# A change to a kernel

A Trainium2 kernel in raw Bass. Each change is traced through the code before it is run; then its result is given, and at the end why.

## The kernel

This version passes the check below. Parts that the changes do not touch are left out, as marked.

~~~python
from contextlib import ExitStack
import concourse.bass as bass
from concourse import mybir
ALU = mybir.AluOpType
ACT = mybir.ActivationFunctionType
F32 = mybir.dt.float32
F16 = mybir.dt.float16
I32 = mybir.dt.int32
U32 = mybir.dt.uint32
AX = mybir.AxisListType
RMAX = bass.bass_isa.ReduceOp.max
P = 128
TOP = 14
EXPONENT = 0x7F800000
TINY = 2.0 ** -100
LN_SCALE = 2.0 ** 10
# ... lines 17 to 22 stand in the diff
        self.eng, self.sem, self.per, self.n = eng, sem, per, 0
        self.base = call * per + start
    def step(self, instruction):
        instruction.then_inc(self.sem, 1)
        self.n += 1
        assert self.n <= self.per
    def wait(self):
        self.eng.wait_ge(self.sem, self.base + self.n)
    def link(self, instruction):
        self.step(instruction)
        self.wait()
# ... lines 34 to 39 left out
def cutter(arena):
    off = [0]
    def take(shape, dtype, at=None):
        n = 1
        for s in shape:
            n *= s
        words = n * (2 if dtype == F16 else 4) // 4
        a = off[0] if at is None else at
        if at is None:
            off[0] += words
        assert a + words <= arena.shape[1], (a + words, arena.shape)
        v = arena[:, a:a + words]
        if dtype != F32:
            v = v.bitcast(dtype)
        names = "abcdef"[:len(shape)]
        if len(shape) > 1:
            v = v.rearrange(f"p ({' '.join(names)}) -> p {' '.join(names)}",
                            **{names[i]: shape[i] for i in range(1, len(shape))})
        return v
    return take, off
class ExpertWeights:
    CH = 8
    SK = 6
    def __init__(self, nc, st, arena, at, w1, b1, w2):
        def sem(name):
            return st.enter_context(nc.semaphore(name))
        self.w1, self.b1, self.w2 = w1, b1, w2
        self.E, self.D, self.F = E, D, F = w1.shape
        self.KD, self.KF = D // P, F // P
        take, _ = cutter(arena[:, at:])
        self.w1s = take([2, self.KD * F], F16)
        self.w2s = None
        self.raw = take([self.KD * F], F32)
        self.b1n, self.b1T = take([P], F32), take([P], F32)
        self.mw, self.mw4, self.mb = take([1], F32), take([4], F32), take([1], F32)
        self.wp2, self.s1, self.s2, self.inv1, self.inv2, self.hb, self.hp2, self.sh = (
            take([1], F32) for _ in range(8))
        self.en = take([E], F32)
        self.b1_loaded, self.b1_turned, self.en_made, self.init = (
            sem(s) for s in ("b1_loaded", "b1_turned", "en_made", "init3"))
        self.raw_loaded = [sem(f"raw_loaded_{c}") for c in range(4)]
        self.mx_step, self.mx_all, self.s_step, self.s_hi, self.s_lo = (
            sem(s) for s in ("wmx_step", "wmx_all", "s_step", "s_hi", "s_lo"))
        self.pool_passed = sem("pool_passed_w")
    def load(self, sp, e, second):
        D, F, KF = self.D, self.F, self.KF
        for c in range(4):
            if second:
                src = self.w2[bass.ds(e, 1), c * (F // 4):(c + 1) * (F // 4), :]\
                    .rearrange("o (j p) d -> p (o j) d", p=P)
                dst = self.raw.rearrange("p (j d) -> p j d", d=D)[:, c * (KF // 4):(c + 1) * (KF // 4), :]
            else:
                src = self.w1[bass.ds(e, 1), c * P:(c + 1) * P, :].rearrange("o p f -> (o p) f")
                dst = self.raw[:, c * F:(c + 1) * F]
            sp.dma_start(dst, src).then_inc(self.raw_loaded[c], 16)
    def reduce_max(self, pool, u):
        pool.wait_ge(self.mx_step, 5 * (u + 1))
        apart(pool, self.pool_passed)
        pool.partition_all_reduce(self.mw, self.mw, P, RMAX).then_inc(self.mx_all, 1)
    def max_part(self, dve, u, c):
# ... lines 100 to 103 left out
        s.step(dve.tensor_reduce(self.mw4[:, c:c + 1], self.raw[:, c * n:(c + 1) * n], AX.X, ALU.max,
                                 apply_absolute_value=True))
# ... lines 106 to 108 left out
    def scales(self, dve, u, second):
        s = Steps(dve, self.s_step, u, self.SK)
        mw, wp2, hp2, hb = self.mw, self.wp2, self.hp2, self.hb
        dve.wait_ge(self.mx_all, u + 1)
        s.link(dve.tensor_scalar(mw, mw, TINY, None, ALU.max))
        s.link(dve.tensor_scalar(wp2.bitcast(I32), mw.bitcast(I32), EXPONENT, None, ALU.bitwise_and))
        if second:
            s.step(dve.tensor_scalar(self.s2.bitcast(I32), wp2.bitcast(I32), -1, float((254 + TOP) << 23),
                                     ALU.mult, ALU.add))
            s.link(dve.tensor_scalar(self.inv2, wp2, hp2[:, 0:1], 2.0 ** (-2 * TOP), ALU.mult, ALU.mult))
            s.n += 2
            dve.sem_inc(self.s_step, 2)
        else:
            s.step(dve.tensor_scalar(self.s1.bitcast(I32), wp2.bitcast(I32), -1, float((254 + TOP) << 23),
                                     ALU.mult, ALU.add))
            s.link(dve.scalar_tensor_tensor(out=hb, in0=mw, scalar=float(self.D), in1=self.mb, op0=ALU.mult,
                                            op1=ALU.add))
            s.link(dve.tensor_scalar(hp2.bitcast(I32), hb.bitcast(I32), EXPONENT, None, ALU.bitwise_and))
            dve.tensor_scalar(self.inv1, wp2, 2.0 ** -TOP / LN_SCALE, None, ALU.mult)
            s.link(dve.tensor_scalar(self.sh.bitcast(I32), hp2.bitcast(I32), -1, float((254 + TOP) << 23),
                                     ALU.mult, ALU.add))
    def split(self, second):
        return (self.w2s, self.s2) if second else (self.w1s, self.s1)
    def high_part(self, act, u, c, second):
# ... lines 133 to 136 left out
        act.mul(w[:, 0, c * n:(c + 1) * n], self.raw[:, c * n:(c + 1) * n], sc[:, 0:1]).then_inc(self.s_hi, 1)
    def low_part(self, dve, u, c, second):
        n = self.KD * self.F // self.CH
        w, sc = self.split(second)
        dve.wait_ge(self.s_hi, self.CH * u + c + 1)
# ... lines 142 to 148 stand in the diff
    IB = 256
    NB = NI // IB
# ... lines 151 to 168 stand in the diff
    Mb = take([2, IB], F32)
    L = take([2, IB], F32)
# ... lines 171 to 178 stand in the diff
    hq = take([KD, IB], F32)
    ch = take([2, 2, D], F16, at)
    feat = take([2, 2, KD, IB], F16)
    e32 = take([KD, IB], F32)
    w1b = take([D], F32)
# ... lines 184 to 187 left out
    ew, ewt = take([NI // P], F32), take([QT], F32)
# ... lines 189 to 199 left out
    hc, wtot, cinv_g, cscale_g = hc_out["hc"], hc_out["wtot"], hc_out["ctx_inv"], hc_out["ctx_scale"]
# ... lines 201 to 206 left out
    with ExitStack() as st:
        def sem(name):
            return st.enter_context(nc.semaphore(name))
        const_loaded, made, tail_zero, tail_loaded, setup = (sem(s) for s in (
# ... lines 211 to 214 left out
        ctx_loaded = [sem(f"ctx_loaded_{g}") for g in range(GROUPS)]
        g_step, g_all, q_all = (sem(s) for s in ("g_step", "g_all", "q_all"))
        c_hi, c_lo, c_kept, ct_done, ct_act, ct_dve = (sem(s) for s in (
            "c_hi", "c_lo", "c_kept", "ct_done", "ct_act", "ct_dve"))
        x_loaded, ln_step, ln_sd, ln_hi, ln_t, et_ready, et_out, q_step, q_hi = (sem(s) for s in (
            "x_loaded", "ln_step", "ln_sd", "ln_hi", "ln_t", "et_ready", "et_out", "q_step", "q_hi"))
        qk_done, scores_ready, max_done, sub_done, exp_done, hi_done, p_ready, slot_free, av_done = (
            sem(s) for s in ("qk_done", "scores_ready", "max_done", "sub_done", "exp_done",
                             "hi_done", "p_ready", "slot_free", "av_done"))
        merge_done, mT_done, dg_step, mb_done, mb_ready, lsum_done, acc_step = (sem(s) for s in (
            "merge_done", "mT_done", "dg_step", "mb_done", "mb_ready", "lsum_done", "acc_step"))
        rows_blank = sem("rows_blank")
        f_hi, f_eh, f_lo, f_out = (sem(s) for s in ("f_hi", "f_eh", "f_lo", "f_out"))
        hc_step, hc_w, e_step = (sem(s) for s in ("hc_step", "hc_w", "e_step"))
        sp_passed, dve_passed = sem("sp_passed"), sem("dve_passed")
        block = st.enter_context(nc.Block())
        LK = 5 * QT + 2
        QK = QT * (KD + 2)
        ACK, HK, EK, DK = KD + 1, 5, 2 * KD, 2 * QT + 2
        @block.sync
        def _(sp):
            def load_x(b):
                sp.dma_start(xs, x[bass.ds(b * IB, IB), :].rearrange("(q p) d -> p q d", p=P))\
                    .then_inc(x_loaded, 16)
# ... lines 239 to 252 left out
            for g in range(GROUPS):
                sp.dma_start(raw[:, g * GT:(g + 1) * GT, :],
                             ctx[g * GT * P:(g + 1) * GT * P, :].rearrange("(j p) d -> p j d", p=P))\
                    .then_inc(ctx_loaded[g], 16)
                if g == 0:
                    with nc.allow_non_contiguous_dma("two columns of w_sim, once"):
                        for n in (1, 2):
                            sp.dma_start(wcol[:, n - 1, :], w_sim[n * D:(n + 1) * D].rearrange("(k p) -> p k", p=P))\
# ... lines 261 to 266 stand in the diff
            sp.dma_start(rows.rearrange("(t p) c -> p t c", p=P), bcast(blank, rows.shape[0] // P))\
                .then_inc(rows_blank, 16)
            for b in range(2):
                sp.wait_ge(ln_step, LK * (b + 1))
                load_x(b + 1)
                store_e(b)
            with sp.Fori(2, NB - 1) as b:
                sp.wait_ge(ln_step, LK * (b + 1))
                load_x(b + 1)
                store_e(b)
# ... lines 277 to 283 stand in the diff
        def _(pool):
            pool.memset(raw[:, JT - 1, :], 0.0).then_inc(tail_zero, 1)
            pool.memset(onesf, 1.0).then_inc(made, 1)
            pool.memset(identf, 0.0).then_inc(made, 1)
            pool.memset(pad, NEVER).then_inc(made, 1)
            pool.memset(zero, 0.0).then_inc(made, 1)
            pool.memset(lneps, LN_EPS / LN_SCALE ** 2).then_inc(made, 1)
            pool.memset(blank, 0.0).then_inc(made, 1)
            pool.wait_ge(made, 6)
            pool.iota(blank[:, D:D + 1].bitcast(U32), pattern=[[0, 1]], base=NI, channel_multiplier=0)\
                .then_inc(made, 1)
            pool.memset(pad[0:JR, :], 0.0).then_inc(made, 1)
            pool.affine_select(out=identf, in_=identf, compare_op=ALU.not_equal, fill=1.0, base=0,
                               pattern=[[-1, P]], channel_multiplier=1).then_inc(made, 1)
            pool.wait_ge(setup, 5)
# ... lines 299 to 304 stand in the diff
                s = Steps(dve, ln_step, b, LK)
                dve.wait_ge(x_loaded, 16 * b + 16)
                for q in range(QT):
                    s.step(dve.bn_stats(stats[:, q, :], xs[:, q, :]))
# ... lines 309 to 377 left out
            def subtract(a):
                dve.tensor_tensor(slot_of(a), slot_of(a), bcast(Mb[:, 0, :], 2), ALU.subtract)\
                   .then_inc(sub_done, 1)
            def low_and_sum(a, first):
                dve.wait_ge(hi_done, a + 1)
                pr = prob[:, bass.ds(a % 3, 1)].rearrange("p o s h i -> p (o s) h i")
                dve.scalar_tensor_tensor(out=pr[:, 1], in0=slot_of(a), scalar=P_SCALE, in1=pr[:, 0],
                                         op0=ALU.mult, op1=ALU.subtract).then_inc(p_ready, 1)
                if first:
                    dve.tensor_copy(L, slot_of(a)).then_inc(slot_free, 1)
                else:
                    dve.wait_ge(slot_free, SLOTS + a)
                    dve.tensor_tensor(L, L, slot_of(a), ALU.add).then_inc(slot_free, 1)
# ... lines 391 to 402 left out
            def take_acc(c):
                s = Steps(dve, acc_step, c, ACK)
                dve.wait_ge(lsum_done, c + 1)
                s.link(dve.reciprocal(R, psL))
                dve.wait_ge(av_done, NP * (c + 1) + 3)
                for k in range(KD):
                    s.step(dve.scalar_tensor_tensor(out=hq[:, k, :], in0=psA[:, k, :], scalar=1 / P_SCALE,
                                                    in1=R, op0=ALU.mult, op1=ALU.mult))
# ... lines 411 to 440 left out
            def pool_update(c):
                s = Steps(dve, hc_step, c, HK)
                s.n = 3
                dve.wait_ge(e_step, EK * (c + 1))
# ... lines 445 to 449 left out
            def iteration(b, first=False, last=False, norms=True):
# ... lines 451 to 469 left out
                for t in range(NP):
# ... lines 471 to 494 left out
                    if norms:
                        if t in (8, 11):
                            query(b + 1, (t - 8) // 3)
                        if t in (10, 12):
# ... lines 499 to 504 stand in the diff
            dve.memset(wtot, 0.0).then_inc(setup, 1)
            dve.wait_ge(made, 9)
            dve.tensor_copy(ident, identf).then_inc(setup, 1)
            dve.wait_ge(const_loaded, 64)
            dve.tensor_reduce(wmx, wcol, AX.X, ALU.max, apply_absolute_value=True).then_inc(setup, 1)
            norm_stats(0)
            s = Steps(dve, setup, 0, 11)
# ... lines 512 to 521 left out
            for g in range(GROUPS):
                dve.wait_ge(ctx_loaded[g], 16)
                dve.tensor_reduce(cmax[:, g * GT:(g + 1) * GT], raw[:, g * GT:(g + 1) * GT, :], AX.X, ALU.max,
                                  apply_absolute_value=True)
# ... lines 526 to 530 left out
            dve.tensor_reduce(cmax[:, JT - 1:JT], raw[:, JT - 1, :], AX.X, ALU.max,
                              apply_absolute_value=True).then_inc(setup, 1)
# ... lines 533 to 553 left out
            running_max(0, NP - 1)
# ... lines 555 to 557 left out
            iteration(1, first=True)
            with dve.Fori(2, NB - 1) as b:
# ... lines 560 to 566 stand in the diff
        @block.scalar
        def _(act):
# ... lines 569 to 580 left out
            def norm_sd(b):
                act.wait_ge(ln_step, LK * b + 2 * QT)
                act.activation(sd, mv[:, :, 1], ACT.Sqrt, bias=lneps[:, 0:1], scale=1 / LN_SCALE ** 2)\
                   .then_inc(ln_sd, 1)
            def norm_hi(b):
                for q in range(QT):
                    act.wait_ge(ln_step, LK * b + 2 * QT + 2 + q)
                    act.copy(eh[:, q, 0, :], xs[:, q, :]).then_inc(ln_hi, 1)
            def norm_turned(b, q, old):
                if old and q == 0:
                    act.wait_ge(et_out, 16 * (b - 1))
                    act.wait_ge(e_step, EK * (b - 1))
                et = eT[:, bass.ds(b % 2, 1)].rearrange("p o s k i -> p (o s k) i")
                act.wait_ge(ln_t, QT * b + q + 1)
                act.copy(et[:, :, q * P:(q + 1) * P], psE).then_inc(et_ready, 1)
            def query_hi(b, q, old):
                if old and q == 0:
                    act.wait_ge(qk_done, NP * b)
                act.wait_ge(q_step, QK * b + (KD + 2) * q + KD + 1)
                act.copy(qT[:, 0, :, q * P:(q + 1) * P], es).then_inc(q_hi, 1)
            def scores(b, t):
                n = b * NP + t
                act.wait_ge(qk_done, n + 1)
# ... lines 604 to 629 left out
            def iteration(b, first=False, last=False, norms=True):
# ... lines 631 to 646 left out
                act.activation(wrow, Mb[:, 1, :], ACT.Exp, bias=neg[:, 0:1], accum_out=ws).then_inc(hc_w, 1)
                for t in range(NP):
# ... lines 649 to 653 left out
                    if norms:
# ... lines 655 to 659 left out
                            norm_turned(b + 1, (t - 6) // 4, True)
                        if t in (9, 12):
# ... lines 662 to 667 stand in the diff
            norm_hi(0)
            for q in range(QT):
# ... lines 670 to 686 left out
            scores(0, NP - 1)
            for q in range(QT):
                query_hi(1, q, True)
            iteration(1, first=True)
            with act.Fori(2, NB - 1) as b:
# ... lines 692 to 697 stand in the diff
        @block.tensor
        def _(pe):
            def turn_e(b, q):
                pe.wait_ge(ln_step, LK * b + 3 * QT + 2 + q)
# ... lines 702 to 706 left out
                mm.then_inc(ln_t, 1)
# ... lines 708 to 716 left out
            def scores(b, t):
# ... lines 718 to 725 left out
                mm.then_inc(qk_done, 1)
# ... lines 727 to 737 left out
            def sums(c):
                pe.wait_ge(slot_free, SLOTS + NP * (c + 1))
# ... lines 740 to 795 left out
            iteration(1, first=True)
            with pe.Fori(2, NB - 1) as b:
                iteration(b)
# ... lines 799 to 836 stand in the diff
    lg, ex, gt = take([QT, E], F32), take([QT, E], F32), take([QT, E], F32)
    lm, lsum, lr = take([QT], F32), take([QT], F32), take([QT], F32)
    m8, ix = take([QT, 8], F32), take([QT, 8], U32)
    ixf = take([2, QT], F32)
    oh = take([2, QT, E], F32)
    mask = take([QT, E], F16)
    count = take([E], F32)
    base, pos, ohp = take([QT, E], F32), take([QT, E], F32), take([2, QT, E], F32)
    pk, kp, dst, away = (take([2, QT], F32) for _ in range(4))
    dsti = [take([2, QT], U32) for _ in range(2)]
    wk, wsum, wi = take([2, QT], F32), take([QT], F32), take([QT], F32)
# ... lines 848 to 854 stand in the diff
    psK = ps[:, 4, 0:2 * QT * E].rearrange("p (n e) -> p n e", e=E)
    psB = ps[:, 4, 0:P]
# ... lines 857 to 866 stand in the diff
            "counted"))
        sent, row_free = [[sem(f"{name}_{v}") for v in range(2)] for name in ("sent", "row_free")]
        sp_passed, dve_passed, pool_passed = (sem(f"{e}_passed_2") for e in ("sp", "dve", "pool"))
        block = st.enter_context(nc.Block())
        YK = 2 * QT + 2 * QT + 1 + 2 * QT
        R1 = 9 + 2 * QT
# ... lines 873 to 884 stand in the diff
                             feats[bass.ds(b, 1)].rearrange("o p f c -> (o p) (f c)")).then_inc(f_loaded[v], 16)
                sp.dma_start(x2[v], x[bass.ds(b * IB, IB), :].rearrange("(q p) d -> p q d", p=P))\
                    .then_inc(x_loaded[v], 16)
            def store(b, v, n):
                sp.wait_ge(y_step, YK * b + 2 * QT)
                apart(sp, sp_passed)
                sp.dma_start(x1_out[bass.ds(b * IB, IB), :].rearrange("(q p) d -> p q d", p=P), x2[v])\
# ... lines 892 to 898 stand in the diff
                for v in range(2):
                    store(2 * n + v, v, n)
# ... lines 901 to 903 left out
                    load(2 * n + v + 2, v)
# ... lines 905 to 907 left out
        def _(pool):
            pool.memset(lneps, LN_EPS / LN_SCALE ** 2).then_inc(made, 1)
            pool.memset(trif, 1.0).then_inc(made, 1)
            pool.iota(tok, pattern=[[P, NI // P]], base=0, channel_multiplier=1).then_inc(made, 1)
            pool.iota(iota8, pattern=[[1, E]], base=0, channel_multiplier=0,
                      allow_small_or_imprecise_dtypes=True).then_inc(made, 1)
            pool.wait_ge(made, 4)
            pool.affine_select(out=trif, in_=trif, compare_op=ALU.is_gt, fill=0.0, base=0,
# ... lines 916 to 923 stand in the diff
            pool.partition_all_reduce(ew.mb, ew.mb, P, RMAX).then_inc(ew.en_made, 1)
            def send(n):
# ... lines 926 to 942 left out
        def _(dve):
# ... lines 944 to 993 left out
            def route_2(c, v, n):
# ... lines 995 to 1013 left out
                s.link(dve.tensor_tensor(wsum, wk[:, 0, :], wk[:, 1, :], ALU.add))
                s.link(dve.tensor_scalar(wsum, wsum, 1e-6, None, ALU.max))
                s.link(dve.reciprocal(wi, wsum))
                s.link(dve.tensor_scalar(wi, wi, tf[:, 0:1], None, ALU.mult))
                info = row[v][:, :, D:D + 4]
                s.step(dve.tensor_copy(info[:, :, 0:1].bitcast(U32).rearrange("p q o -> p (q o)"),
                                       tok[:, bass.ds(c * QT, QT)]))
# ... lines 1021 to 1076 stand in the diff
                if routed:
                    route_1(b - 1)
                y_part(b, v, 1)
# ... lines 1080 to 1090 stand in the diff
                body(2 * n + 1, 1, n)
            dve.wait_ge(ew.en_made, 2)
            for n in range(NB // 2 - LAST, NB // 2):
                for v in range(2):
                    body(2 * n + v, v, n)
                    m = 2 * (n - NB // 2 + LAST) + v
# ... lines 1097 to 1101 left out
                    if m == 1:
                        ew.scales(dve, 0, False)
            route_1(NB - 1)
# ... lines 1105 to 1117 stand in the diff
                    for q in range(QT):
                        act.wait_ge(turned, QT * c + q + 1)
                        act.copy(xT[:, q].rearrange("p s k i -> p (s k) i"), psR[q]).then_inc(xt_ready, 1)
                    act.wait_ge(r_step, RK * c + 3)
                    act.activation(ex, lg, ACT.Exp).then_inc(e_done, 1)
                act.wait_ge(y_step, YK * b + 4 * QT)
                act.activation(sd, mv[:, :, 1], ACT.Sqrt, bias=lneps[:, 0:1], scale=1 / LN_SCALE ** 2)\
                   .then_inc(sd_done, 1)
                act.wait_ge(row_free[v], n + 1)
                for q in range(QT):
                    act.wait_ge(y_step, YK * b + 4 * QT + 2 + q)
                    act.copy(halves[v][:, q, 0:D], xn[:, q, :]).then_inc(hi_done, 1)
# ... lines 1130 to 1135 left out
            act.wait_ge(made, 5)
# ... lines 1137 to 1141 left out
            for n in range(NB // 2 - LAST, NB // 2):
                for v in range(2):
                    body(2 * n + v, v, n)
                    m = 2 * (n - NB // 2 + LAST) + v
                    if m >= 2:
                        for c in (2 * m - 4, 2 * m - 3):
                            ew.high_part(act, 0, c, False)
# ... lines 1149 to 1160 stand in the diff
                if part == 1:
                    mm.then_inc(y_done, 1)
# ... lines 1163 to 1170 left out
            def router(c):
                pe.wait_ge(xt_ready, QT * (c + 1))
                for q in range(QT):
                    for k in range(KD):
                        for s, r in ((0, 0), (0, 1), (1, 0)):
                            mm = pe.matmul(psG[:, q, :], xT[:, q, s, k, :], wrs[:, k, r, :],
                                           start=(k + s + r == 0), stop=(k == KD - 1 and s == 1))
                mm.then_inc(logits, 1)
            def counts(c):
                pe.wait_ge(r_step, RK * c + R1)
                pe.matmul(psK[:, 0:QT, :], tri, mask, start=True, stop=True)
# ... lines 1182 to 1201 stand in the diff
                body(2 * n + 1, 1, n)
            turn_rows(NB - 1, 1)
            router(NB - 1)
            counts(NB - 1)
def experts(nc, ps, arena, cst, ew, b2, rows, out):
    E, D, F, KD, KF, CH, SK = ew.E, ew.D, ew.F, ew.KD, ew.KF, ew.CH, ew.SK
# ... lines 1208 to 1212 left out
    take, _ = cutter(arena[:, :EARLY])
# ... lines 1214 to 1230 left out
    with ExitStack() as st:
        def sem(name):
            return st.enter_context(nc.semaphore(name))
        x_loaded, x_turned, xt_ready, a_step = (sem(s) for s in ("rows_loaded", "x_turned", "xt3_ready", "a_step"))
        h_done, g_done, h_hi, h_lo = (sem(s) for s in ("h_done", "g_done", "h_hi", "h_lo"))
        o_done, o_bias, o_scaled, added, b2_loaded = (sem(s) for s in (
            "o_done", "o_bias", "o_scaled", "added", "b2_loaded"))
        sp_passed = sem("sp_passed_3")
# ... lines 1239 to 1241 left out
        def _(sp):
            def load_rows(e):
                sp.dma_start(Xr, rows[bass.ds(e * CAP, CAP), :].rearrange("(t p) c -> p t c", p=P))\
                    .then_inc(x_loaded, 16)
# ... lines 1246 to 1264 left out
        def _(pool):
            def add_rows(e, more=True):
                for t in range(ST):
                    pool.wait_ge(o_scaled, ST * e + t + 1)
                    apart(pool, ew.pool_passed)
                    pool.indirect_dma_start(
                        out=out, out_offset=bass.IndirectOffsetOnAxis(ap=tk[1][:, t:t + 1], axis=0),
                        in_=oa[t % 2], in_offset=None, bounds_check=NT - 1, oob_is_err=False,
                        compute_op=ALU.add).then_inc(added, 16)
# ... lines 1274 to 1282 left out
        def _(dve):
# ... lines 1284 to 1339 left out
        def _(act):
# ... lines 1341 to 1344 left out
            def layer_1(e):
                for f in range(KF):
# ... lines 1347 to 1355 left out
                    act.mul(hT[:, f, 0, :], h32[f % 2], sh[:, 0:1]).then_inc(h_hi, 1)
                    if 5 <= f < 5 + CH:
                        ew.high_part(act, 2 * e + 1, f - 5, True)
            def layer_2(e, more=True):
                for t in range(ST):
# ... lines 1361 to 1369 left out
                    act.mul(oa[t % 2], o32[t % 2], al[1][:, t:t + 1]).then_inc(o_scaled, 1)
# ... lines 1371 to 1378 left out
        def _(pe):
            def turn(e, t):
                if t >= 2:
                    pe.wait_ge(xt_ready, ST * e + t - 1)
                elif t == 0:
                    pe.wait_ge(x_loaded, 16 * (e + 1))
# ... lines 1385 to 1425 left out
def gated_layer(nc, x, ctx, g_x, g_f, w_sim, b_sim, w_qv, b_qv, w_r, b_r, w1, b1, w2, b2, out):
    x, ctx, out = (a.rearrange("o n d -> (o n) d") for a in (x, ctx, out))
    NI, D = x.shape
    E = w_r.shape[1]
    CAP = max(1, int(1.25 * NI / E))
    ROW = D + 4
    with ExitStack() as st:
        def sbuf(name, shape, dtype):
            return st.enter_context(nc.sbuf_tensor(name, shape, dtype))[:]
        arena = sbuf("arena", [P, 52400], F32)
        cst = {"ident": sbuf("ident", [P, P], F16), "identf": sbuf("identf", [P, P], F32),
               "onesf": sbuf("onesf", [P, P], F32)}
        pooled = sbuf("pooled", [P, 8], F32)
        hc = {"hc": pooled[:, 0:4], "wtot": pooled[:, 4:5], "ctx_inv": pooled[:, 5:6], "ctx_scale": pooled[:, 6:7]}
# ... lines 1440 to 1448 stand in the diff
def kernel(**inputs):
    import numpy as np
# ... lines 1451 to 1462 left out
~~~

## The check

Each version is built for the chip and then run in the instruction-level simulator with its race detector on. The run must end, and the outputs must be finite and agree with the reference within bounds. A version can fail by a data race, a semaphore race, a deadlock, NaN or inf, wrong values, a read of memory that it has not written, or a refusal by the build. The simulator fills memory that was never written with NaN and refuses most reads of bytes that still belong to an earlier tile.

## Change 1, to the kernel above

~~~diff
--- before.py
+++ after.py
@@ -17,6 +17,7 @@
 P_SCALE = 2.0 ** 15
 LN_EPS = 1e-5
 EARLY = 30000
+SMALL = 51700
 NEVER = -1e30
 class Steps:
     def __init__(self, eng, sem, call, per, start=0):
@@ -142,7 +143,118 @@
         dve.scalar_tensor_tensor(out=w[:, 1, c * n:(c + 1) * n], in0=self.raw[:, c * n:(c + 1) * n],
                                  scalar=sc[:, 0:1], in1=w[:, 0, c * n:(c + 1) * n], op0=ALU.mult,
                                  op1=ALU.subtract).then_inc(self.s_lo, 1)
-def attention(nc, ps, arena, cst, x, ctx, w_sim, b_sim, feats, rows, hc_out):
+class MergeOperands:
+    def __init__(self, nc, st, arena, at, NB, w_qv, b_qv, g_x, g_f, w_r, b_r, hc):
+        def sem(name):
+            return st.enter_context(nc.semaphore(name))
+        self.w_qv, self.b_qv, self.g_x, self.g_f, self.w_r, self.b_r, self.hc = w_qv, b_qv, g_x, g_f, w_r, b_r, hc
+        self.D = D = w_qv.shape[1]
+        self.KD = KD = D // P
+        self.FT = FT = 3 * KD
+        E = w_r.shape[1]
+        take, off = cutter(arena)
+        self.W = take([4 * KD, D], F32)
+        self.Wt = take([FT, 2, D], F16)
+        self.ft0 = take([3, 2, KD, 256], F16)
+        self.x20 = take([2, D], F32)
+        self.end = off[0]
+        take, _ = cutter(arena[:, at:])
+        self.bqb, self.brb = take([D], F32), take([E], F32)
+        self.wr, self.wrs = take([KD, E], F32), take([KD, 2, E], F16)
+        self.mx = take([5], F32)
+        self.u, self.up2, self.sig, self.rp2, self.rsc = (take([1], F32) for _ in range(5))
+        self.sc3 = take([3], F32)
+        self.cY, self.cR, self.tx, self.tf, self.rw = (take([1], F32) for _ in range(5))
+        self.gx, self.gf = take([1], F32), take([1], F32)
+        self.hcn = take([KD], F32)
+        self.t1 = take([2], F32)
+        self.w_loaded = [sem(f"w_loaded_{n}") for n in range(4)]
+        self.p_loaded, self.mx_done, self.mx_router, self.mx_all, self.prep, self.w_hi, self.w_lo, self.t_done = (
+            sem(s) for s in ("p_loaded", "mx_done", "mx_router", "mx_all", "prep", "w_hi", "w_lo", "t_done"))
+        self.f_loaded = [sem("f_loaded_0"), sem("f_loaded_1")]
+        self.x_loaded = [sem("x2_loaded_0"), sem("x2_loaded_1")]
+    def load_small(self, sp):
+        sp.dma_start(self.bqb, self.b_qv.partition_broadcast(P)).then_inc(self.p_loaded, 16)
+        sp.dma_start(self.brb, self.b_r.partition_broadcast(P)).then_inc(self.p_loaded, 16)
+        sp.dma_start(self.gx, self.g_x.partition_broadcast(P)).then_inc(self.p_loaded, 16)
+        sp.dma_start(self.gf, self.g_f.partition_broadcast(P)).then_inc(self.p_loaded, 16)
+        sp.dma_start(self.wr, self.w_r.rearrange("(k p) e -> p k e", p=P)).then_inc(self.p_loaded, 16)
+    def load_weights(self, sp):
+        for n in range(4):
+            part = slice(n * self.KD, (n + 1) * self.KD)
+            sp.dma_start(self.W[:, part, :], self.w_qv.rearrange("(c p) d -> p c d", p=P)[:, part, :])\
+                .then_inc(self.w_loaded[n], 16)
+    def sum_part(self, act, n):
+        act.wait_ge(self.w_loaded[n], 16)
+        size = self.KD * self.D
+        act.activation(self.Wt.rearrange("p c s d -> p (c s d)")[:, 0:size],
+                       self.W.rearrange("p c d -> p (c d)")[:, n * size:(n + 1) * size], ACT.Abs,
+                       accum_out=self.mx[:, n:n + 1]).then_inc(self.mx_done, 1)
+    def max_router(self, dve):
+        dve.wait_ge(self.p_loaded, 80)
+        dve.tensor_reduce(self.mx[:, 4:5], self.wr.rearrange("p k e -> p (k e)"), AX.X, ALU.max,
+                          apply_absolute_value=True).then_inc(self.mx_router, 1)
+    def reduce_max(self, pool):
+        pool.wait_ge(self.mx_router, 1)
+        pool.wait_ge(self.mx_done, 4)
+        pool.partition_all_reduce(self.mx, self.mx, P, RMAX).then_inc(self.mx_all, 1)
+    def scales(self, dve):
+        mx, t1, u, up2, sig, sc3, rp2, rsc, wr, wrs = (
+            self.mx, self.t1, self.u, self.up2, self.sig, self.sc3, self.rp2, self.rsc, self.wr, self.wrs)
+        cinv = self.hc["ctx_inv"]
+        dve.wait_ge(self.mx_all, 1)
+        s = Steps(dve, self.prep, 0, 40)
+        s.link(dve.scalar_tensor_tensor(out=t1[:, 0:1], in0=mx[:, 3:4], scalar=32.0, in1=mx[:, 0:1],
+                                        op0=ALU.mult, op1=ALU.add))
+        s.link(dve.tensor_scalar(t1[:, 0:1], t1[:, 0:1], 1 / LN_SCALE, TINY, ALU.mult, ALU.max))
+        s.link(dve.scalar_tensor_tensor(out=t1[:, 1:2], in0=mx[:, 2:3], scalar=32.0, in1=mx[:, 1:2],
+                                        op0=ALU.mult, op1=ALU.max))
+        s.link(dve.scalar_tensor_tensor(out=u, in0=t1[:, 1:2], scalar=cinv, in1=t1[:, 0:1],
+                                        op0=ALU.mult, op1=ALU.max))
+        s.link(dve.tensor_scalar(up2.bitcast(I32), u.bitcast(I32), EXPONENT, None, ALU.bitwise_and))
+        s.link(dve.tensor_scalar(sig.bitcast(I32), up2.bitcast(I32), -1, float((254 + TOP) << 23),
+                                 ALU.mult, ALU.add))
+        s.step(dve.tensor_scalar(sc3[:, 0:1], sig, 1 / LN_SCALE, None, ALU.mult))
+        s.step(dve.tensor_scalar(sc3[:, 1:2], sig, cinv, None, ALU.mult))
+        s.step(dve.tensor_scalar(sc3[:, 2:3], sig, cinv, 32.0, ALU.mult, ALU.mult))
+        s.link(dve.tensor_scalar(t1[:, 0:1], mx[:, 4:5], TINY, None, ALU.max))
+        s.link(dve.tensor_scalar(rp2.bitcast(I32), t1[:, 0:1].bitcast(I32), EXPONENT, None, ALU.bitwise_and))
+        s.step(dve.tensor_scalar(self.cR, rp2, 2.0 ** -TOP / LN_SCALE, None, ALU.mult))
+        s.link(dve.tensor_scalar(rsc.bitcast(I32), rp2.bitcast(I32), -1, float((254 + TOP) << 23),
+                                 ALU.mult, ALU.add))
+        s.link(dve.tensor_scalar(wrs[:, :, 0, :], wr, rsc[:, 0:1], None, ALU.mult))
+        s.step(dve.scalar_tensor_tensor(out=wrs[:, :, 1, :], in0=wr, scalar=rsc[:, 0:1], in1=wrs[:, :, 0, :],
+                                        op0=ALU.mult, op1=ALU.subtract))
+        self.steps = s.n
+    def fold_hc(self, dve):
+        s = Steps(dve, self.prep, 0, 40)
+        s.n = self.steps
+        s.link(dve.reciprocal(self.rw, self.hc["wtot"]))
+        s.link(dve.tensor_scalar(self.hcn, self.hc["hc"], self.rw[:, 0:1], 1 / LN_SCALE, ALU.mult, ALU.mult))
+        for k in range(self.KD):
+            s.step(dve.scalar_tensor_tensor(out=self.W[:, k, :], in0=self.W[:, 3 * self.KD + k, :],
+                                            scalar=self.hcn[:, k:k + 1], in1=self.W[:, k, :], op0=ALU.mult,
+                                            op1=ALU.add))
+        self.steps = s.n
+    def factors(self, dve):
+        s = Steps(dve, self.prep, 0, 40)
+        s.n = self.steps
+        dve.wait_ge(self.t_done, 2)
+        s.step(dve.tensor_scalar(self.cY, self.up2, self.tx[:, 0:1], 2.0 ** -TOP, ALU.mult, ALU.mult))
+        s.step(dve.tensor_scalar(self.bqb, self.bqb, self.tx[:, 0:1], None, ALU.mult))
+    def gates(self, act):
+        act.wait_ge(self.p_loaded, 80)
+        act.activation(self.tx, self.gx, ACT.Tanh).then_inc(self.t_done, 1)
+        act.activation(self.tf, self.gf, ACT.Tanh).then_inc(self.t_done, 1)
+    def high(self, act, k, ready):
+        act.wait_ge(self.prep, ready)
+        act.mul(self.Wt[:, k, 0, :], self.W[:, k, :], self.sc3[:, k // self.KD:k // self.KD + 1]).then_inc(self.w_hi, 1)
+    def low(self, dve, k):
+        dve.wait_ge(self.w_hi, k + 1)
+        dve.scalar_tensor_tensor(out=self.Wt[:, k, 1, :], in0=self.W[:, k, :],
+                                 scalar=self.sc3[:, k // self.KD:k // self.KD + 1],
+                                 in1=self.Wt[:, k, 0, :], op0=ALU.mult, op1=ALU.subtract).then_inc(self.w_lo, 1)
+def attention(nc, ps, arena, cst, x, ctx, w_sim, b_sim, feats, rows, hc_out, mg):
     D = x.shape[1]
     KD = D // P
     NI, J = x.shape[0], ctx.shape[0]
@@ -151,18 +263,22 @@
     QT = IB // P
     JT = -(-J // P)
     NP = JT // 2
+    FT = mg.FT
     JR = J - (JT - 1) * P
     AHEAD = 5
     SLOTS = NP + AHEAD
     assert JT == 2 * NP
     take, off = cutter(arena)
     ctxT = take([2, KD, JT * P], F16)
+    qT = take([2, KD, IB], F16)
+    eT = take([2, 2, KD, IB], F16)
+    xs = take([QT, D], F32)
+    eh = take([QT, 2, D], F16)
+    assert off[0] == mg.end
     S = take([SLOTS, 2, IB], F32)
     at = off[0]
     ctxN = take([JT, 2, D], F16)
     raw = take([JT, D], F32, at)
-    eT = take([2, 2, KD, IB], F16)
-    qT = take([2, KD, IB], F16)
     prob = take([3, 2, 2, IB], F16)
     M = take([2, IB], F32)
     Mc = take([IB], F32)
@@ -171,8 +287,6 @@
     R = take([IB], F32)
     wrow = take([IB], F32)
     dg = take([2, QT, P], F32)
-    xs = take([QT, D], F32)
-    eh = take([QT, 2, D], F16)
     es = take([KD, P], F32)
     ehs = take([2, IB], F32)
     at = off[0]
@@ -261,6 +375,7 @@
                                 .then_inc(const_loaded, 16)
                     sp.dma_start(w1b, w_sim[0:D].partition_broadcast(P)).then_inc(const_loaded, 16)
                     sp.dma_start(bs, b_sim.partition_broadcast(P)).then_inc(const_loaded, 16)
+            mg.load_small(sp)
             sp.wait_ge(tail_zero, 1)
             sp.dma_start(raw[0:JR, JT - 1, :], ctx[(JT - 1) * P:J, :]).then_inc(tail_loaded, 16)
             sp.wait_ge(made, 9)
@@ -277,7 +392,15 @@
                 store_f(b - 2)
             store_f(NB - 3)
             store_e(NB - 1)
+            sp.wait_ge(qk_done, NP * NB)
+            mg.load_weights(sp)
             store_f(NB - 2)
+            sp.wait_ge(e_step, EK * NB)
+            sp.wait_ge(ln_step, LK * NB)
+            sp.dma_start(mg.ft0.rearrange("p f s k i -> p (f s k i)"), feats[0].rearrange("p f c -> p (f c)"))\
+                .then_inc(mg.f_loaded[0], 16)
+            sp.wait_ge(ln_t, QT * NB)
+            sp.dma_start(mg.x20, x[0:IB, :].rearrange("(q p) d -> p q d", p=P)).then_inc(mg.x_loaded[0], 16)
             store_f(NB - 1)
             sp.wait_ge(rows_blank, 16)
         @block.gpsimd
@@ -299,6 +422,7 @@
             pool.partition_all_reduce(wmx, wmx, P, RMAX).then_inc(q_all, 1)
             pool.wait_ge(g_step, 1)
             pool.partition_all_reduce(gmax, gmax, P, RMAX).then_inc(g_all, 1)
+            mg.reduce_max(pool)
         @block.vector
         def _(dve):
             def norm_stats(b):
@@ -499,6 +623,13 @@
                             query_lo(b + 1, (t - 10) // 2)
                     if not last and t + AHEAD < NP:
                         running_max(b, t + AHEAD)
+                    if last:
+                        if t == 6:
+                            mg.max_router(dve)
+                        if t == 9:
+                            mg.scales(dve)
+                        if t == 10:
+                            mg.fold_hc(dve)
             dve.sem_inc(slot_free, SLOTS)
             dve.memset(top, NEVER).then_inc(setup, 1)
             dve.memset(hc, 0.0).then_inc(setup, 1)
@@ -560,7 +691,11 @@
                 iteration(b)
             iteration(NB - 1, norms=False)
             iteration(NB, last=True, norms=False)
-            take_acc(NB - 1)
+            for k in range(FT):
+                mg.low(dve, k)
+                if k == FT // 2:
+                    take_acc(NB - 1)
+                    mg.factors(dve)
             for k in range(KD):
                 products(NB - 1, k)
                 lows(NB - 1, k)
@@ -662,6 +797,8 @@
                             query_hi(b + 1, (t - 9) // 3, True)
                     if not last and t + AHEAD < NP:
                         scores(b, t + AHEAD)
+                    if last and 4 <= t < 8:
+                        mg.sum_part(act, t - 4)
             act.sem_inc(scores_ready, 2)
             act.wait_ge(made, 9)
             norm_sd(0)
@@ -692,6 +829,10 @@
                 iteration(b)
             iteration(NB - 1, norms=False)
             iteration(NB, last=True, norms=False)
+            for k in range(FT):
+                mg.high(act, k, mg.steps)
+                if k == 2:
+                    mg.gates(act)
             for k in range(KD):
                 high_hq(NB - 1, k)
                 high_eh(NB - 1, k)
@@ -799,38 +940,28 @@
             iteration(NB - 1, norms=False)
             iteration(NB, last=True, norms=False)
             sums(NB - 1)
-def merge_and_route(nc, ps, arena, cst, x, w_qv, b_qv, g_x, g_f, w_r, b_r, feats, rows, x1_out, hc_in, ew):
+def merge_and_route(nc, ps, arena, cst, x, feats, rows, x1_out, mg, ew):
     D = x.shape[1]
     KD = D // P
     NI = x.shape[0]
     IB = 256
     NB, QT = NI // IB, IB // P
-    E = w_r.shape[1]
+    E = ew.E
     CAP = rows.shape[0] // E
     NS = E * CAP
-    FT = 3 * KD
+    FT = mg.FT
     ROW = rows.shape[1]
     LAST = 3
     assert ew.CH == 4 * LAST - 4
     FAR = 8192.0
-    take, _ = cutter(arena[:, :EARLY])
-    Wt = take([FT, 2, D], F16)
-    ft = [take([3, 2, KD, IB], F16) for _ in range(2)]
-    W = take([4 * KD, D], F32)
-    x2 = [take([QT, D], F32) for _ in range(2)]
+    take, _ = cutter(arena[:, mg.end:EARLY])
+    Wt = mg.Wt
+    ft = [mg.ft0, take([3, 2, KD, IB], F16)]
+    x2 = [mg.x20, take([QT, D], F32)]
     xn = take([QT, D], F32)
     row = [take([QT, ROW], F32) for _ in range(2)]
     halves = [r.bitcast(F16) for r in row]
     xT = take([QT, 2, KD, P], F16)
-    bqb, brb = take([D], F32), take([E], F32)
-    wr, wrs = take([KD, E], F32), take([KD, 2, E], F16)
-    mx = take([5], F32)
-    u, up2, sig, rp2, rsc = (take([1], F32) for _ in range(5))
-    sc3 = take([3], F32)
-    cY, cR, tx, tf, rw = (take([1], F32) for _ in range(5))
-    gx, gf = take([1], F32), take([1], F32)
-    hcn = take([KD], F32)
-    t1 = take([2], F32)
     stats, mv, sd, rs = take([QT, 6], F32), take([QT, 2], F32), take([QT], F32), take([QT], F32)
     lneps = take([1], F32)
     iota8, tok = take([E], F32), take([NI // P], U32)
@@ -848,7 +979,7 @@
     tri, ones = take([P], F16), take([P], F16)
     trif = take([P], F32)
     ident = cst["ident"]
-    hc, wtot, cinv, cscale = hc_in["hc"], hc_in["wtot"], hc_in["ctx_inv"], hc_in["ctx_scale"]
+    bqb, brb, wrs, cY, cR, tf = mg.bqb, mg.brb, mg.wrs, mg.cY, mg.cR, mg.tf
     psY = [ps[:, 0:2, :], ps[:, 6:8, :]]
     psR = [ps[:, n, :].bitcast(F16).rearrange("p (c i) -> p c i", i=P) for n in (2, 5)]
     psG = ps[:, 3, 0:QT * E].rearrange("p (i e) -> p i e", e=E)
@@ -857,10 +988,8 @@
     with ExitStack() as st:
         def sem(name):
             return st.enter_context(nc.semaphore(name))
-        w_loaded, p_loaded, made, mx_done, mx_all, prep, w_hi, w_lo, t_done = (sem(s) for s in (
-            "w_loaded", "p_loaded", "made2", "mx_done", "mx_all", "prep", "w_hi", "w_lo", "t_done"))
-        f_loaded = [sem("f_loaded_0"), sem("f_loaded_1")]
-        x_loaded = [sem("x2_loaded_0"), sem("x2_loaded_1")]
+        made, start = sem("made2"), sem("start")
+        f_loaded, x_loaded = mg.f_loaded, mg.x_loaded
         x_stored = [sem("x1_stored_0"), sem("x1_stored_1")]
         y_done, y_step, sd_done, hi_done, turned, xt_ready, logits, e_done, r_step, counted = (sem(s) for s in (
             "y_done", "y_step", "sd_done", "row_hi", "turned", "xt_ready", "logits", "e_done", "r_step",
@@ -873,12 +1002,6 @@
         RK = R1 + 17 + QT
         @block.sync
         def _(sp):
-            sp.dma_start(W, w_qv.rearrange("(c p) d -> p c d", p=P)).then_inc(w_loaded, 16)
-            sp.dma_start(bqb, b_qv.partition_broadcast(P)).then_inc(p_loaded, 16)
-            sp.dma_start(brb, b_r.partition_broadcast(P)).then_inc(p_loaded, 16)
-            sp.dma_start(gx, g_x.partition_broadcast(P)).then_inc(p_loaded, 16)
-            sp.dma_start(gf, g_f.partition_broadcast(P)).then_inc(p_loaded, 16)
-            sp.dma_start(wr, w_r.rearrange("(k p) e -> p k e", p=P)).then_inc(p_loaded, 16)
             sp.dma_start(ew.b1n, ew.b1.rearrange("e (f p) -> (e f) p", p=P)).then_inc(ew.b1_loaded, 16)
             def load(b, v):
                 sp.dma_start(ft[v].rearrange("p f s k i -> p (f s k i)"),
@@ -892,7 +1015,6 @@
                     .then_inc(x_stored[v], 16)
                 sp.wait_ge(x_stored[v], 16 * (n + 1))
                 apart(sp, sp_passed)
-            load(0, 0)
             load(1, 1)
             ew.load(sp, 0, False)
             with sp.Fori(0, NB // 2 - 1) as n:
@@ -916,8 +1038,6 @@
                                pattern=[[1, P]], channel_multiplier=-1).then_inc(made, 1)
             pool.sem_inc(row_free[0], 1)
             pool.sem_inc(row_free[1], 1)
-            pool.wait_ge(mx_done, 5)
-            pool.partition_all_reduce(mx, mx, P, RMAX).then_inc(mx_all, 1)
             pool.iota(ew.en, pattern=[[1, E]], base=0, channel_multiplier=0,
                       allow_small_or_imprecise_dtypes=True).then_inc(ew.en_made, 1)
             pool.wait_ge(ew.init, 1)
@@ -1021,56 +1141,14 @@
                 s.step(dve.tensor_tensor(info[:, :, 1:3], wk.rearrange("p k q -> p q k"), spread(wi, 2), ALU.mult))
                 s.step(dve.tensor_copy(info[:, :, 3], ixf[:, 0, :]))
                 assert s.n == RK, (s.n, RK)
-            dve.wait_ge(w_loaded, 16)
-            dve.wait_ge(p_loaded, 80)
-            for n in range(4):
-                dve.tensor_reduce(mx[:, n:n + 1], W[:, n * KD:(n + 1) * KD, :].rearrange("p c d -> p (c d)"),
-                                  AX.X, ALU.max, apply_absolute_value=True).then_inc(mx_done, 1)
-            dve.tensor_reduce(mx[:, 4:5], wr.rearrange("p k e -> p (k e)"), AX.X, ALU.max,
-                              apply_absolute_value=True).then_inc(mx_done, 1)
-            dve.wait_ge(mx_all, 1)
-            s = Steps(dve, prep, 0, 40)
-            s.link(dve.scalar_tensor_tensor(out=t1[:, 0:1], in0=mx[:, 3:4], scalar=32.0, in1=mx[:, 0:1],
-                                            op0=ALU.mult, op1=ALU.add))
-            s.link(dve.tensor_scalar(t1[:, 0:1], t1[:, 0:1], 1 / LN_SCALE, TINY, ALU.mult, ALU.max))
-            s.link(dve.scalar_tensor_tensor(out=t1[:, 1:2], in0=mx[:, 2:3], scalar=32.0, in1=mx[:, 1:2],
-                                            op0=ALU.mult, op1=ALU.max))
-            s.link(dve.scalar_tensor_tensor(out=u, in0=t1[:, 1:2], scalar=cinv, in1=t1[:, 0:1],
-                                            op0=ALU.mult, op1=ALU.max))
-            s.link(dve.tensor_scalar(up2.bitcast(I32), u.bitcast(I32), EXPONENT, None, ALU.bitwise_and))
-            s.link(dve.tensor_scalar(sig.bitcast(I32), up2.bitcast(I32), -1, float((254 + TOP) << 23),
-                                     ALU.mult, ALU.add))
-            s.step(dve.tensor_scalar(sc3[:, 0:1], sig, 1 / LN_SCALE, None, ALU.mult))
-            s.step(dve.tensor_scalar(sc3[:, 1:2], sig, cinv, None, ALU.mult))
-            s.step(dve.tensor_scalar(sc3[:, 2:3], sig, cinv, 32.0, ALU.mult, ALU.mult))
-            s.link(dve.tensor_scalar(t1[:, 0:1], mx[:, 4:5], TINY, None, ALU.max))
-            s.link(dve.tensor_scalar(rp2.bitcast(I32), t1[:, 0:1].bitcast(I32), EXPONENT, None, ALU.bitwise_and))
-            s.step(dve.tensor_scalar(cR, rp2, 2.0 ** -TOP / LN_SCALE, None, ALU.mult))
-            s.link(dve.tensor_scalar(rsc.bitcast(I32), rp2.bitcast(I32), -1, float((254 + TOP) << 23),
-                                     ALU.mult, ALU.add))
-            s.link(dve.tensor_scalar(wrs[:, :, 0, :], wr, rsc[:, 0:1], None, ALU.mult))
-            s.step(dve.scalar_tensor_tensor(out=wrs[:, :, 1, :], in0=wr, scalar=rsc[:, 0:1], in1=wrs[:, :, 0, :],
-                                            op0=ALU.mult, op1=ALU.subtract))
-            s.link(dve.reciprocal(rw, wtot))
-            s.link(dve.tensor_scalar(hcn, hc, rw[:, 0:1], 1 / LN_SCALE, ALU.mult, ALU.mult))
-            for k in range(KD):
-                s.step(dve.scalar_tensor_tensor(out=W[:, k, :], in0=W[:, 3 * KD + k, :], scalar=hcn[:, k:k + 1],
-                                                in1=W[:, k, :], op0=ALU.mult, op1=ALU.add))
-            dve.wait_ge(t_done, 2)
-            s.step(dve.tensor_scalar(cY, up2, tx[:, 0:1], 2.0 ** -TOP, ALU.mult, ALU.mult))
-            s.step(dve.tensor_scalar(bqb, bqb, tx[:, 0:1], None, ALU.mult))
             dve.wait_ge(made, 5)
+            s = Steps(dve, start, 0, 5)
             s.step(dve.tensor_copy(tri, trif))
             s.step(dve.memset(ones, 1.0))
             s.step(dve.memset(count, 0.0))
             for v in range(2):
                 s.step(dve.memset(row[v][:, :, D:D + 4], 0.0))
-            ready = s.n
             s.wait()
-            for k in range(FT):
-                dve.wait_ge(w_hi, k + 1)
-                dve.scalar_tensor_tensor(out=Wt[:, k, 1, :], in0=W[:, k, :], scalar=sc3[:, k // KD:k // KD + 1],
-                                         in1=Wt[:, k, 0, :], op0=ALU.mult, op1=ALU.subtract).then_inc(w_lo, 1)
             def body(b, v, n, routed=True):
                 dve.wait_ge(x_loaded[v], 16 * (n + 1))
                 y_part(b, v, 0)
@@ -1080,11 +1158,11 @@
                 norm_part(b, v, n)
                 if routed:
                     route_2(b - 1, 1 - v, n if v else n - 1)
+            body(0, 0, 0, routed=False)
             dve.wait_ge(ew.b1_loaded, 16)
             dve.tensor_reduce(ew.mb, ew.b1n, AX.X, ALU.max, apply_absolute_value=True).then_inc(ew.init, 1)
             dve.wait_ge(ew.b1_turned, 1)
             dve.tensor_copy(ew.b1T, psB).then_inc(ew.init, 1)
-            body(0, 0, 0, routed=False)
             body(1, 1, 0)
             with dve.Fori(1, NB // 2 - LAST) as n:
                 body(2 * n, 0, n)
@@ -1105,13 +1183,6 @@
             route_2(NB - 1, 1, NB // 2 - 1)
         @block.scalar
         def _(act):
-            act.wait_ge(p_loaded, 80)
-            act.activation(tx, gx, ACT.Tanh).then_inc(t_done, 1)
-            act.activation(tf, gf, ACT.Tanh).then_inc(t_done, 1)
-            for k in range(FT):
-                if k == 0:
-                    act.wait_ge(prep, 17 + KD)
-                act.mul(Wt[:, k, 0, :], W[:, k, :], sc3[:, k // KD:k // KD + 1]).then_inc(w_hi, 1)
             def body(b, v, n, routed=True):
                 if routed:
                     c = b - 1
@@ -1149,12 +1220,10 @@
             tail(NB - 1)
         @block.tensor
         def _(pe):
-            def merge(b, v, q, part, first=False, old=True):
+            def merge(b, v, q, part, old):
                 if old and part == 0:
                     pe.wait_ge(y_step, YK * (b - 2) + 2 * q + 2)
                 for k in range(part * FT // 2, (part + 1) * FT // 2):
-                    if first:
-                        pe.wait_ge(w_lo, k + 1)
                     for s, r in ((0, 0), (0, 1), (1, 0)):
                         mm = pe.matmul(psY[v][:, q, :], ft[v][:, k // KD, s, k % KD, q * P:(q + 1) * P], Wt[:, k, r, :],
                                        start=(k + s + r == 0), stop=(k == FT - 1 and s == 1))
@@ -1182,20 +1251,19 @@
                 pe.matmul(psK[:, QT:2 * QT, :], ones, mask, start=True, stop=True).then_inc(counted, 1)
             def body(b, v, n, routed=True, old=True):
                 pe.wait_ge(f_loaded[v], 16 * (n + 1))
-                merge(b, v, 0, 0, not routed, old)
-                merge(b, v, 0, 1, not routed, old)
+                merge(b, v, 0, 0, old)
+                merge(b, v, 0, 1, old)
                 if routed:
                     turn_rows(b - 1, 1 - v)
-                merge(b, v, 1, 0, not routed, old)
+                merge(b, v, 1, 0, old)
                 if routed:
                     router(b - 1)
-                merge(b, v, 1, 1, not routed, old)
+                merge(b, v, 1, 1, old)
                 if routed:
                     counts(b - 1)
+            body(0, 0, 0, routed=False, old=False)
             pe.wait_ge(ew.b1_loaded, 16)
             pe.transpose(psB, ew.b1n, cst["identf"]).then_inc(ew.b1_turned, 1)
-            pe.wait_ge(prep, 24 + KD)
-            body(0, 0, 0, routed=False, old=False)
             body(1, 1, 0, old=False)
             with pe.Fori(1, NB // 2) as n:
                 body(2 * n, 0, n)
@@ -1440,9 +1508,10 @@
         ps = st.enter_context(nc.psum_tensor("ps", [P, 8, 512], F32))
         feats = nc.dram_tensor("feats", [NI // 256, P, 3, 2048], F16, kind="Internal").ap()
         rows = nc.dram_tensor("rows", [E * CAP, ROW], F32, kind="Internal").ap()
-        attention(nc, ps, arena, cst, x, ctx, w_sim, b_sim, feats, rows, hc)
+        mg = MergeOperands(nc, st, arena, SMALL, NI // 256, w_qv, b_qv, g_x, g_f, w_r, b_r, hc)
+        attention(nc, ps, arena[:, :SMALL], cst, x, ctx, w_sim, b_sim, feats, rows, hc, mg)
         ew = ExpertWeights(nc, st, arena, EARLY, w1, b1, w2)
-        merge_and_route(nc, ps, arena, cst, x, w_qv, b_qv, g_x, g_f, w_r, b_r, feats, rows, out, hc, ew)
+        merge_and_route(nc, ps, arena, cst, x, feats, rows, out, mg, ew)
         experts(nc, ps, arena, cst, ew, b2, rows, out)
 _INS = ['x', 'ctx_1024', 'g_xattn', 'g_ffn', 'L0_xattn_w_sim', 'L0_xattn_b_sim', 'L0_xattn_W_qv', 'L0_xattn_b_qv',
         'L0_ffn_w_router', 'L0_ffn_b_router', 'L0_ffn_w1', 'L0_ffn_b1', 'L0_ffn_w2', 'L0_ffn_b2']
~~~

### Trace

1. Hunks in diff order.
- `SMALL = 51700` splits the arena.
- `MergeOperands` holds `W`, `Wt`, `ft0`, `x20` at the arena's start and small operands from `SMALL`, with their semaphores and helpers.
- `attention`: `qT, eT, xs, eh` move directly behind `ctxT`.
- SP: `load_small` early; `load_weights`, `ft0` and `x20` loads late.
- Pool: `mg.reduce_max`.
- DVE: last iteration t = 6, 9, 10; afterwards `low`, `take_acc`, `factors`.
- ACT: `sum_part` at t = 4..7; afterwards `high`, `gates`.
- `merge_and_route`: weight preparation is removed, memory is taken from `mg.end`, semaphore `start` is new, body 0 moves before the b1 work.
- Top level: `mg` is built, and attention gets `arena[:, :SMALL]`.

2. Sizes. `feats` has 2048 = 2·KD·256, so KD = 4 and D = 512. `W` is 16·512 = 8192 words, `Wt` 12·2·512/2 = 6144, `ft0` 3072, `x20` 1024, so `mg.end` = 18432. In attention, `ctxT` is 512·JT, then 1024 + 2048 + 1024 + 1024 = 5120. `assert off[0] == mg.end` needs JT = 26, hence NP = 13. This fits the existing `t in (10, 12)` and makes t = 10 a real trip. JT itself comes from an input shape that is not printed.

3. Overlay: `W` 0..8192 and `Wt` 8192..14336 cover `ctxT` (to 13312) and `qT` (to 14336). `ft0` 14336..17408 covers `eT` and `xs`. `x20` 17408..18432 covers `eh` exactly.

4. Is `ctxT` still read when `W` arrives? SP does `sp.wait_ge(qk_done, NP * NB)` before `load_weights`. Every `scores` ends with `mm.then_inc(qk_done, 1)`, and the Trainium skill's TensorE page says matmuls finish in program order. The last increment covers all reads of `ctxT` and `qT`. ACT reaches `Wt` only after `w_loaded`, so it inherits that order. This closes.

5. Does the SP wait lock up? `sum_part` at t = 4 waits for loads that need qk_done = 13·NB, `store_f(NB - 3)` and `store_e(NB - 1)`. The last iteration issues no scores (`if not last`), so the QK work belongs to earlier iterations. The stores belong to earlier blocks too. `store_f(NB - 2)` comes after the loads and does not hold them up. DVE waits at t = 9 for `mx_all`, needing ACT through t = 7 and its own t = 6 router step; Pool is otherwise idle. No cycle appears in the printed lines.

6. `sum_part` uses `ACT.Abs` with `accum_out`. The ScalarE tables page says the accumulator adds along the free dim, so `mx[:, 0:4]` hold sums, not maxima. Are values then wrong? A sum of 2048 magnitudes is at least their maximum, so `u` remains an upper bound, and `sig` and `cY` both derive from the same `up2`. The scale falls by perhaps 2^9, leaving high parts near 2^5. fp16's smallest step, 2^-24, is still about 2^-29 of that. Neither overflow nor material loss follows.

7. The four `sum_part` calls write the same `Wt[0:2048]` scratch. Its data is never read. They are same-engine writes, and ScalarE is strict FIFO in the PSUM and TensorE pages, though that alone is no completion wait. Whether the detector objects to such a write pair is not shown; some risk stays. Before `high(0)` rewrites it, `mx_done` 4 → `mx_all` → `prep` gives an actual completion order.

8. `prep` count. `scales`: six links (6), three steps (9), `t1` (10), `rp2` (11), `cR` (12), `rsc` (13), two `wrs` (15). `fold_hc`: two links (17), four steps (21). `factors` adds 2 but leaves `self.steps` at 21. ACT traces after `@block.vector`, so `high` waits for 21, which covers every folded `W`. Increments 22 and 23 come after `low(6)`, which already needs w_hi = 7, so they cannot satisfy the wait early. In `scales` and `fold_hc` every dependent read follows a `link`; `wrs` part 1 is covered by the next link.

9. `W` producers: four DMA semaphores, each waited at 16 by ACT. DVE gets the order through `mx_done`, Pool and `mx_all`. Small operands: p_loaded 80 is all five DMAs, waited by DVE in `max_router` and ACT in `gates`. `factors` has t_done 2 and a linked `up2`; ACT issues `gates` after k = 2, DVE needs it at k = 6. No reversal.

10. `fold_hc` reads `hc` and `wtot` at t = 10 instead of after attention. Is `pool_update(NB - 1)` earlier? Its call and lines 445 to 449 are left out. The printed `norm_turned` waits at t = 6 for e_step of block b - 1, so the eT-based steps run early enough for an update before t = 10. A missing order on `hc_step` cannot be established from print.

11. `ft0` over `xs` and `eT`: `ln_step` LK·NB closes the normalization reads of `xs`, including the ACT copy through the DVE chain. `e_step` EK·NB closes DVE reads of `eT`; it is the gate `norm_turned` itself uses for reuse, next to `et_out`. The other `eT` reader is the `store_e(NB - 1)` DMA, and no printed `et_out` wait precedes the `ft0` DMA. The DMA page says queue order does not order DMAs. `store_e` is left out. Its old schedule ends with `store_f(NB - 1)` and `rows_blank` alone, so waits for finished feature stores probably sit inside the store helpers, as in phase two's `store` with `sp.wait_ge(x_stored...)`. This remains a risk, not a finding.

12. `x20` over `eh`: `sp.wait_ge(ln_t, QT * NB)` covers the transposes that read it. DVE's low writes precede them through `ln_step`. The `store_e` part of `feats[0]` was stored NB - 1 blocks earlier, with ACT waiting on `et_out` meanwhile; the `store_f` part came later.

13. `Wt` tail: `high(10)` and `high(11)` write old `qT`, free by step 4. `low` waits `w_hi`. `take_acc` at k = 6 touches `hq`, outside the overlay, and needs only PE's `sums`.

14. Attention space: known takes end at 18432 + 9216 + 13312 + 1536 + 512 + 256 + 1024 + 512 + 512 + 512 + 512 + 1024 + 2048 + 1024 + 512 = 50944, leaving 756 words (3024 bytes) for left-out takes. `blank` needs at least 513 of them. The total cannot be formed. The small block uses 538 + 9E = 610 of 700 for E = 8. Merge's large takes are 8208 of 11568.

15. Merge. Waits removed with the blocks include `w_lo`, `prep`, `mx_*`; their work finishes before the block ends. f_loaded[0] and x_loaded[0] get 16 from attention's loads, exactly what trip 0 waits for, as `load(0, 0)` gave. `start` makes five steps and waits five. PE uses `tri` only after `r_step`, which follows that wait.

16. `psB` and `psK` share bank 4. PE now runs body 0, the b1 transpose, body 1; `counts(0)` waits `r_step`, which DVE gives in body 1, after copying `psB`. Body 0 is unrouted and never touches bank 4. Closed.

17. Weighing: the printed code yields no certain fault. The riskiest new access is the `ft0` load over `eT`; `sp.wait_ge(e_step, EK * NB)` closes the engine reads, with the store's completion left to unprinted lines. Next are the early `hc` read and the scratch writes. Should one fail, a data race is likeliest. The forecast is a pass with moderate confidence.

Verdict before the run: it passes the check (chance of passing: 62 in 100).

### Result

The version passed the check.

## Why change 1 passed

A near version failed with a data race:

~~~text
RaceCondition: Single-core race (core 0)
WRITE(arena) without proper synchronization with prior op WRITE(arena) that updates f_loaded_0 to 16, but this WRITE only waited on f_loaded_0 >= 0. Both are SDMA packets (numbered per (queue, engine) ring, over the whole run, in the order their producers registered them): prior is packets on HWDGE queue of SP (qSPDynamicHW) engines 0,1,2,3,4,5,6,7,8,9,10,11,12,13,14,15 (#67 on engine 0); current is packets on HWDGE queue of SP (qSPDynamicHW) engines 0,1,2,3,4,5,6,7,8,9,10,11,12,13,14,15 (#68 on engine 0): same ring (engine 0), but no packet from #67 up to (not including) #68 carries DMB or WB [cut]
[cut]
~~~

From that version to this one:

~~~diff
--- before.py
+++ after.py
@@ -157,6 +157,6 @@
         self.Wt = take([FT, 2, D], F16)
         self.ft0 = take([3, 2, KD, 256], F16)
-        self.x20 = take([2, D], F32, off[0] + 2 * 2 * KD * 256 // 2 - 3 * KD * 256)
-        self.end = off[0] + 2 * 2 * KD * 256 // 2 - 3 * KD * 256 + 2 * D
+        self.x20 = take([2, D], F32)
+        self.end = off[0]
         take, _ = cutter(arena[:, at:])
         self.bqb, self.brb = take([D], F32), take([E], F32)
@@ -274,4 +274,5 @@
     eT = take([2, 2, KD, IB], F16)
     xs = take([QT, D], F32)
+    eh = take([QT, 2, D], F16)
     assert off[0] == mg.end
     S = take([SLOTS, 2, IB], F32)
@@ -287,5 +288,4 @@
     wrow = take([IB], F32)
     dg = take([2, QT, P], F32)
-    eh = take([QT, 2, D], F16)
     es = take([KD, P], F32)
     ehs = take([2, IB], F32)
@@ -397,7 +397,8 @@
             store_f(NB - 2)
             sp.wait_ge(e_step, EK * NB)
+            sp.wait_ge(ln_step, LK * NB)
             sp.dma_start(mg.ft0.rearrange("p f s k i -> p (f s k i)"), feats[0].rearrange("p f c -> p (f c)"))\
                 .then_inc(mg.f_loaded[0], 16)
-            sp.wait_ge(ln_step, LK * NB)
+            sp.wait_ge(ln_t, QT * NB)
             sp.dma_start(mg.x20, x[0:IB, :].rearrange("(q p) d -> p q d", p=P)).then_inc(mg.x_loaded[0], 16)
             store_f(NB - 1)
~~~

The easiest place to break is the pair of late SP loads into `ft0` and `x20`, with no wait on `f_loaded[0]` between them. They may run together only because their bytes are disjoint. With KD = 4, `ft0` holds 3072 words at 14336..17408. `self.x20 = take([2, D], F32)` then takes 17408..18432.

The near version gave `x20` the offset `off[0] + 2 * 2 * KD * 256 // 2 - 3 * KD * 256`, which is 17408 + 2048 - 3072 = 16384. That put `x20` on the last 1024 words of `ft0`. Its message fits: a write to the arena after the write that brings `f_loaded_0` to 16, with that semaphore waited only to 0, from neighbouring packets #67 and #68 on one SP ring. The message names neither buffer, but in the printed code only the `ft0` load brings `f_loaded[0]` from 0 to 16, and the next DMA that SP issues is the `x20` load.

The deciding rule, from the message and the Trainium skill's DMA page, is that two DMAs on one queue are not ordered in their writes.

Moving `x20` up puts it over `eh`, newly placed at 17408..18432. `sp.wait_ge(ln_t, QT * NB)` holds its load until the transposes reading `eh` are done. `sp.wait_ge(ln_step, LK * NB)`, now before the `ft0` load, protects `xs`, which lies under the end of `ft0`.

The trace in hindsight. The forecast was right. Steps 2 and 3 decided it: their ranges recount correctly and keep `ft0` and `x20` apart; step 12 names the `ln_t` wait for `eh`.

Step 10 is false in "The printed `norm_turned` waits at t = 6": that call stands under `if norms`, and the last iteration has `norms=False`. The last call from a loop iteration is for block NB - 1 and waits only `EK * (NB - 2)`. Step 13 says that `take_acc` "needs only PE's `sums`", but the printed code also waits for `av_done`. Step 14 leaves its 756 words to left-out takes, but the printed `ew, ewt` must come out of them too.

Steps 10, 11 and 12 rested on left-out lines for `pool_update`, `store_e` and the finished store of `feats[0]`; step 14 could not form the space total. For the checker, the pass settles these and the repeated scratch writes of step 7; it settles nothing about the chip.

To carry over. When a change overlays the next phase's load buffers on dying ones, compute every explicit offset in words: two loads without a completion wait between them need disjoint bytes, and each must be ordered after the last reader of what it covers.
